# A change to a kernel

A Trainium2 kernel in Tile for eight cores. Each change is traced through the code before it is run; then its result is given, and at the end why.

## The inputs

From the reference program:

~~~python
kernel_name = 'mk_macaron_d1_jaxref_r8_2306fb'
~~~

The reference program's inputs, by name, type and shape, before any split over the cores:

~~~text
L0_attn_x: bfloat16 [1, 1024, 256]
L0_attn_w_qkv: bfloat16 [256, 768]
L0_attn_w_g: bfloat16 [256, 256]
L0_attn_w_proj: bfloat16 [256, 256]
L0_attn_gn_weight: bfloat16 [256]
L0_attn_gn_bias: bfloat16 [256]
L0_ffn_gate_w: bfloat16 [256, 768]
L0_ffn_up_w: bfloat16 [256, 768]
L0_ffn_down_w: bfloat16 [768, 256]
L0_ffn_gate_scale: bfloat16 [768]
L0_ffn_up_scale: bfloat16 [768]
L0_ffn_down_scale: bfloat16 [256]
~~~

## The kernel

This version passes the check below.

~~~python
import ml_dtypes
import numpy as np
import concourse.bass as bass
import concourse.tile as tile
from concourse import mybir
from concourse.libnrt import PhysicalAddress, get_dma_mask_from_physical, logical_to_physical_core_id
F32 = mybir.dt.float32
BF16 = mybir.dt.bfloat16
FP16 = mybir.dt.float16
I16 = mybir.dt.int16
ACTF = mybir.ActivationFunctionType
ALU = mybir.AluOpType
AX = mybir.AxisListType
ENG = mybir.EngineType
EPS = 1e-5
GROUPS = [list(range(8))]
SENDERS = [(1, 2), (3, 4, 5), (6, 7)]
def input_shard_spec():
    return {"L0_attn_x": (None, ("core_a", "core_b", "hbm"), None)}
def _core_tables():
    C, H, D, T = 256, 16, 16, 1024
    d = np.arange(C)
    j = d // 2
    dim_scale = (2.0 * j + 0.4 * C) / (1.4 * C)
    inv_freq = 1.0 / 10000.0 ** (2.0 * j / C)
    pos = np.arange(T, dtype=np.float64)[:, None]
    scale = dim_scale[None, :] ** (pos / 512.0)
    ang = inv_freq[None, :] * pos
    gamma = 1.0 - 2.0 ** (-5.0 - (d // D))
    dec = gamma[None, :] ** pos
    sgn = np.where(d % 2 == 0, -1.0, 1.0)[None, :]
    cos, sin = np.cos(ang) * scale, np.sin(ang) * scale * sgn
    qf, kf = dec * D ** -0.5, EPS / dec
    tab = np.concatenate([cos * kf, sin * kf, cos * qf, sin * qf], axis=1)
    earlier = np.zeros((8, 128, 7, 128))
    for r in range(8):
        for c in range(r):
            earlier[r, :, c] = np.eye(128)
    return tab.astype(ml_dtypes.bfloat16), earlier.reshape(8 * 128, 7 * 128).astype(ml_dtypes.bfloat16)
def _consts():
    p = np.arange(128)
    causal = (p[:, None] % 64 <= np.arange(64)[None, :]).astype(np.float64)
    same = (p[:, None] // 16 == p[None, :] // 16).astype(np.float64)
    pair = (p[:, None] // 32 == p[None, :] // 32).astype(np.float64)
    blk32 = ((p[:, None] % 32) // 16 == np.arange(32)[None, :] // 16).astype(np.float64)
    rest = np.concatenate([same, same / 16.0, pair, causal, blk32], axis=1)
    return np.eye(128).astype(ml_dtypes.bfloat16), rest.astype(ml_dtypes.bfloat16)
def kernel(tc, ins, outs):
    nc = tc.nc
    pid = nc.sync.partition_id()
    tab_np, earlier_np = _core_tables()
    id_np, rest_np = _consts()
    dram = dict(
        tab=nc.inline_tensor(tab_np, name="xpos_tab"),
        earlier=nc.inline_tensor(earlier_np, name="earlier_chunks"),
        ident=nc.inline_tensor(id_np, name="ident_mat"),
        rest=nc.inline_tensor(rest_np, name="const_mats"),
    )
    with (
        tc.sbuf_pool(name="sb", bufs=1) as sb,
        tc.psum_pool(name="ps", bufs=7) as ps,
        tc.psum_pool(name="pw", bufs=1) as pw,
        tc.manual_schedule(engines={ENG.PE, ENG.Activation, ENG.DVE, ENG.Pool, ENG.SP}),
    ):
        _body(tc, nc, ins, outs, pid, dram, sb, ps, pw)
def _body(tc, nc, ins, outs, pid, dram, sb, ps, pw):
    V, A, G, P, S = nc.vector, nc.scalar, nc.gpsimd, nc.tensor, nc.sync
    out = outs[0]
    x = ins["L0_attn_x"]
    def bank(shape, dt=F32, name="bank"):
        return ps.tile(shape, dt, tag="b", name=name)
    def t(shape, dt, name):
        return sb.tile(shape, dt, name=name)
    x_sb = t([128, 256], BF16, "x_sb")
    S.dma_start(out=x_sb[:], in_=x[0])
    ident = t([128, 128], BF16, "ident")
    A.dma_start(out=ident[:], in_=dram["ident"][:, :])
    wg_r = t([128, 2, 768], BF16, "wg_r")
    wu_r = t([128, 2, 768], BF16, "wu_r")
    wd_r = t([128, 6, 256], BF16, "wd_r")
    gview = ins["L0_ffn_gate_w"][:, :].rearrange("(k p) i -> p k i", p=128)
    uview = ins["L0_ffn_up_w"][:, :].rearrange("(k p) i -> p k i", p=128)
    dview = ins["L0_ffn_down_w"][:, :].rearrange("(k p) o -> p k o", p=128)
    for h in range(2):
        s = slice(h * 384, (h + 1) * 384)
        S.dma_start(out=wg_r[:, :, s], in_=gview[:, :, s])
        S.dma_start(out=wu_r[:, :, s], in_=uview[:, :, s])
    for h in range(2):
        S.dma_start(out=wd_r[:, 3 * h:3 * h + 3, :], in_=dview[:, 3 * h:3 * h + 3, :])
    gnv = t([6, 128], BF16, "gnv")
    S.dma_start(out=gnv[0:2, :], in_=ins["L0_attn_gn_weight"][:].rearrange("(a b) -> a b", b=128))
    S.dma_start(out=gnv[2:4, :], in_=ins["L0_attn_gn_bias"][:].rearrange("(a b) -> a b", b=128))
    wqkv = t([128, 2, 768], BF16, "wqkv")
    qview = ins["L0_attn_w_qkv"][:, :].rearrange("(k p) i -> p k i", p=128)
    S.dma_start(out=wqkv[:, :, 512:768], in_=qview[:, :, 512:768])
    S.dma_start(out=wqkv[:, :, 0:512], in_=qview[:, :, 0:512])
    wpr = t([128, 2, 256], BF16, "wpr")
    S.dma_start(out=wpr[:], in_=ins["L0_attn_w_proj"][:, :].rearrange("(k p) i -> p k i", p=128))
    tab = t([128, 4, 256], BF16, "tab")
    S.dma_start(out=tab[:], in_=dram["tab"][bass.ds(pid * 128, 128), :].rearrange("p (a c) -> p a c", a=4))
    cst = t([128, 480], BF16, "cst")
    S.dma_start(out=cst[:], in_=dram["rest"][:, :])
    same16, blk16, pair = (cst[:, 128 * i:128 * i + 128] for i in range(3))
    causal, blk32 = cst[:, 384:448], cst[:, 448:480]
    wgt = t([128, 2, 256], BF16, "wgt")
    S.dma_start(out=wgt[:], in_=ins["L0_attn_w_g"][:, :].rearrange("(k p) i -> p k i", p=128))
    gs_b = t([128, 768], BF16, "gs_b")
    S.dma_start(out=gs_b[:], in_=ins["L0_ffn_gate_scale"][:].unsqueeze(0).broadcast_to([128, 768]))
    ds_b = t([128, 256], BF16, "ds_b")
    S.dma_start(out=ds_b[:], in_=ins["L0_ffn_down_scale"][:].unsqueeze(0).broadcast_to([128, 256]))
    mci = t([128, 7, 128], BF16, "mci")
    S.dma_start(out=mci[:], in_=dram["earlier"][bass.ds(pid * 128, 128), :].rearrange("p (c t) -> p c t", c=7))
    epst = t([128, 1], F32, "epst")
    V.memset(epst[:], EPS)
    warm = t([128, 512], BF16, "warm")
    V.memset(warm[:], 0.0)
    def eps_matrix(value, name):
        hi = float(np.asarray(value / 64, ml_dtypes.bfloat16))
        m = t([128, 128], BF16, name)
        for i, part in enumerate((hi, value / 64 - hi)):
            G.memset(m[64 * i:64 * i + 64, :], part)
        return m
    A.preload_act_table_set("abs_reciprocal_sqrt_and_small")
    vec = t([12, 128], BF16, "vec")
    G.dma_start(out=vec[0:6, :], in_=ins["L0_ffn_gate_scale"][:].rearrange("(a b) -> a b", b=128))
    G.dma_start(out=vec[6:12, :], in_=ins["L0_ffn_up_scale"][:].rearrange("(a b) -> a b", b=128))
    G.dma_start(out=gnv[4:6, :], in_=ins["L0_ffn_down_scale"][:].rearrange("(a b) -> a b", b=128))
    phalf = t([128, 1], F32, "phalf")
    G.memset(phalf[:], 0.5)
    meanm = t([128, 128], BF16, "meanm")
    G.memset(meanm[:], 1.0 / 256)
    ones = t([128, 128], BF16, "ones")
    G.memset(ones[:], 1.0)
    v_eo = t([128, 544], BF16, "v_eo")
    V.memset(v_eo[:], 0.0)
    k_eo = t([128, 544], BF16, "k_eo")
    V.memset(k_eo[:], 0.0)
    eps1, eps2 = eps_matrix(EPS, "eps1"), eps_matrix(EPS * EPS, "eps2")
    allx = []
    for h, ranks in enumerate(SENDERS):
        a = t([128, len(ranks), 256], BF16, f"allx{h}")
        allx.append(a)
    for a in allx[:2]:
        G.memset(a[:], 0.0)
    wps = pw.tile([128, 512], F32, name="wps")
    def keep_warm(n, cols=512):
        for _ in range(n):
            P.matmul(wps[:, 0:cols], lhsT=warm[:, 0:128], rhs=warm[:, 0:cols], start=True, stop=True)
    def eo(tile_):
        v = tile_[:].rearrange("p (e x) -> p e x", e=2)[:, :, 0:256]
        return v.rearrange("p e (i z) -> p e i z", z=32)[:, :, :, 0:16]
    def by_parity(ap):
        return ap.rearrange("p (i e d) -> p e i d", e=2, d=16)
    Q0 = 2.0 ** -8 * (1 + 2.0 ** -13)
    BIG = 1.5 * 2.0 ** 30
    wg_q = t([128, 2, 768], FP16, "wg_q")
    wu_q = t([128, 2, 768], FP16, "wu_q")
    wd_q = t([128, 6, 256], FP16, "wd_q")
    def q1(dst, src, eng):
        if eng is A:
            A.mul(dst, src, Q0)
        elif eng is G:
            G.tensor_scalar(dst, src, Q0, 1.0, ALU.mult, ALU.mult)
        else:
            V.tensor_scalar(dst, src, Q0, None, ALU.mult)
    def q2(dst, eng=V):
        hi = dst.bitcast(I16)
        eng.tensor_scalar(hi, hi, BIG, BIG, ALU.add, ALU.subtract)
    h0, h1 = slice(0, 384), slice(384, 768)
    keep_warm(7)
    st1 = t([128, 6], F32, "st1")
    V.bn_stats(st1[:], x_sb[:])
    mv1 = t([128, 2], F32, "mv1")
    V.bn_aggr(mv1[:], st1[:])
    rs1 = t([128, 1], F32, "rs1")
    A.activation(rs1[:], mv1[:, 1:2], ACTF.Abs_reciprocal_sqrt, bias=epst[:])
    A.preload_act_table_set("silu_and_others")
    xc1 = t([128, 256], BF16, "xc1")
    V.tensor_scalar(xc1[:], x_sb[:], mv1[:, 0:1], None, ALU.subtract)
    xn1 = t([128, 256], BF16, "xn1")
    V.tensor_scalar(xn1[:], xc1[:], rs1[:], None, ALU.mult)
    def transposes(src, name):
        tp = bank([128, 2, 128], BF16, name)
        for m in range(2):
            P.transpose(tp[:, m, :], src[:, m * 128:(m + 1) * 128], ident[:])
        return tp
    q1(wg_q[:, :, h0], wg_r[:, :, h0], V)
    q2(wg_q[:, :, h0])
    xnp = transposes(xn1, "xnp")
    xT1 = t([128, 2, 128], BF16, "xT1")
    V.tensor_copy(xT1[:], xnp[:])
    vps = bank([128, 12], BF16, "vps")
    P.transpose(vps[:], vec[:], ident[:12, :12])
    xcp = transposes(xc1, "xcp")
    xcT = t([128, 2, 128], BF16, "xcT")
    A.copy(xcT[:], xcp[:])
    keep_warm(1, 128)
    def proj(i, w, xT, name):
        p = bank([128, 128], name=f"{name}{i}")
        for k in range(2):
            P.matmul(p[:], lhsT=w[:, k, i * 128:(i + 1) * 128], rhs=xT[:, k, :], start=k == 0, stop=k == 1)
        return p
    def act_gate(i, pg, sg):
        A.activation(sg[:, i, :], pg[:], ACTF.Silu, scale=vecs[:, i:i + 1])
    def fuse(i, pu, sg, fT):
        V.scalar_tensor_tensor(fT[:, i, :], pu[:], vecs[:, 6 + i:7 + i], sg[:, i, :], op0=ALU.mult, op1=ALU.mult)
    fT1 = t([128, 6, 128], BF16, "fT1")
    sg1 = t([128, 6, 128], BF16, "sg1")
    acc1 = bank([128, 2, 128], name="acc1")
    def down_T(i):
        for m in range(2):
            P.matmul(
                acc1[:, m, :], lhsT=wd_q[:, i, m * 128:(m + 1) * 128], rhs=fT1[:, i, :],
                start=i == 0 and m == 0, stop=i == 5 and m == 1,
            )
    d0, d1 = wd_q[:, 0:3, :], wd_q[:, 3:6, :]
    q1(wu_q[:, :, h0], wu_r[:, :, h0], V)
    vecs = t([128, 14], F32, "vecs")
    V.tensor_scalar(vecs[:, 0:12], vps[:], 256.0, None, ALU.mult)
    q2(wu_q[:, :, h0])
    q1(wg_q[:, :, h1], wg_r[:, :, h1], G)
    q1(wu_q[:, :, h1], wu_r[:, :, h1], V)
    q2(wg_q[:, :, h1])
    q1(d0, wd_r[:, 0:3, :], G)
    q1(d1, wd_r[:, 3:6, :], G)
    gps = bank([128, 6], BF16, "gps")
    gns = t([128, 4], F32, "gns")
    pus = t([128, 2, 128], BF16, "pus")
    pg = [proj(i, wg_q, xT1, "pg") for i in range(3)]
    for i in range(3):
        act_gate(i, pg[i], sg1)
    pu = [proj(i, wu_q, xT1, "pu") for i in range(3)]
    for j in (1, 2):
        A.mul(pus[:, j - 1, :], pu[j][:], vecs[:, 6 + j:7 + j])
    fuse(0, pu[0], sg1, fT1)
    q2(wu_q[:, :, h1])
    V.tensor_mul(fT1[:, 1:3, :], pus[:], sg1[:, 1:3, :])
    q2(d0)
    for i in range(3, 6):
        act_gate(i, proj(i, wg_q, xT1, "pg"), sg1)
        p = proj(i, wu_q, xT1, "pu")
        if i == 5:
            q2(d1)
        fuse(i, p, sg1, fT1)
    P.transpose(gps[:], gnv[:], ident[:6, :6])
    for i in range(6):
        down_T(i)
    A.copy(gns[:], gps[:, 0:4])
    A.mul(vecs[:, 12:14], gps[:, 4:6], 128.0)
    meanb = t([128, 256], BF16, "meanb")
    G.tensor_tensor(meanb[:], x_sb[:], xc1[:], op=ALU.subtract)
    G.memset(allx[2][:], 0.0)
    allu = t([128, 8, 64], BF16, "allu")
    exchange = tc.collective(replica_groups=GROUPS, shared_outs=[allu[:]], sems=1)
    cc = exchange.__enter__()
    (recv,) = cc.sems
    vw = wqkv[:, :, 512:768].rearrange("p k (h d) -> p k h d", d=16)
    vsum = t([128, 2, 16], F32, "vsum")
    vmean = t([128, 2, 16], F32, "vmean")
    def center_v(k):
        V.tensor_reduce(vsum[:, k], vw[:, k], axis=AX.X, op=ALU.add)
        G.tensor_scalar(vmean[:, k], vsum[:, k], -1.0 / 16, 1.0, ALU.mult, ALU.mult)
        G.tensor_tensor(vw[:, k], vw[:, k], vmean[:, k].unsqueeze(2).broadcast_to([128, 16, 16]), op=ALU.add)
    center_v(0)
    dsh = t([128, 256], BF16, "dsh")
    wds = t([128, 6, 256], BF16, "wds")
    wg2 = t([128, 2, 768], BF16, "wg2")
    gs2 = t([128, 768], BF16, "gs2")
    def fold(j):
        k, h = j % 2, slice(384 * (j // 2), 384 * (j // 2) + 384)
        G.tensor_tensor(wg2[:, k, h], wg_q[:, k, h], gs2[:, h], op=ALU.mult)
    def scale_down(i):
        V.scalar_tensor_tensor(
            wds[:, i, :], wd_q[:, i, :], vecs[:, 6 + i:7 + i], dsh[:], op0=ALU.mult, op1=ALU.mult
        )
    wprw = t([128, 2, 256], BF16, "wprw")
    wprb = t([128, 2, 256], BF16, "wprb")
    wcw = t([128, 2, 256], BF16, "wcw")
    wcb = t([128, 2, 256], BF16, "wcb")
    A.mul(wprw[:, 0, :], wpr[:, 0, :], gns[:, 0:1])
    wtp = bank([128, 2, 256], BF16, "wtp")
    for m in range(2):
        for k in range(2):
            P.transpose(wtp[:, m, k * 128:(k + 1) * 128], wpr[:, k, m * 128:(m + 1) * 128], ident[:])
    wprT = t([128, 2, 256], BF16, "wprT")
    A.copy(wprT[:], wtp[:])
    A.mul(wprw[:, 1, :], wpr[:, 1, :], gns[:, 1:2])
    xa = t([128, 2, 128], BF16, "xa")
    for m in range(2):
        V.scalar_tensor_tensor(
            xa[:, m, :], acc1[:, m, :], vecs[:, 12 + m:13 + m], xcT[:, m, :], op0=ALU.mult, op1=ALU.add
        )
    vcol = bank([128, 1], name="vcol")
    P.matmul(vcol[:], lhsT=eps2[:], rhs=ones[:, 0:1], start=True, stop=False)
    mps = bank([128, 128], name="mps")
    for m in range(2):
        P.matmul(mps[:], lhsT=meanm[:], rhs=xa[:, m, :], start=m == 0, stop=m == 1)
    center_v(1)
    keep_warm(1)
    xT2 = t([128, 2, 128], BF16, "xT2")
    for m in range(2):
        V.tensor_tensor(xT2[:, m], xa[:, m], mps[:], op=ALU.subtract)
    pmp = bank([128, 2], name="pmp")
    for k in range(2):
        for m in range(2):
            P.matmul(
                pmp[:, k:k + 1], lhsT=wprT[:, m, k * 128:(k + 1) * 128], rhs=meanm[:, 0:1],
                start=k == 0 and m == 0, stop=k == 1 and m == 1,
            )
    pmean = t([128, 2], F32, "pmean")
    A.copy(pmean[:], pmp[:])
    def center_proj(dst, k, c):
        V.tensor_scalar(
            dst[:, k, :], wpr[:, k, :], pmean[:, k:k + 1], gns[:, c:c + 1], ALU.subtract, ALU.mult
        )
    center_proj(wcw, 0, 0)
    kp = bank([128, 256], name="kp")
    for k in range(2):
        P.matmul(kp[:], lhsT=xT2[:, k, :], rhs=wqkv[:, k, 256:512], start=k == 0, stop=k == 1)
    sqe = t([128, 2, 128], BF16, "sqe")
    A.activation(sqe[:], xT2[:], ACTF.Square, scale=float((EPS / 256) ** 0.5))
    qp = bank([128, 256], name="qp")
    for k in range(2):
        P.matmul(qp[:], lhsT=xT2[:, k, :], rhs=wqkv[:, k, 0:256], start=k == 0, stop=k == 1)
    for k in range(2):
        P.matmul(vcol[:], lhsT=sqe[:, k, :], rhs=ones[:, 0:1], start=False, stop=k == 1)
    vp = bank([128, 256], name="vp")
    for k in range(2):
        P.matmul(vp[:], lhsT=xT2[:, k, :], rhs=wqkv[:, k, 512:768], start=k == 0, stop=k == 1)
    def swapped(ap):
        return ap.rearrange("p (a two) -> p a two", two=2)[:, :, ::-1]
    def pairs(ap):
        return ap.rearrange("p (a two) -> p a two", two=2)
    q_sb = t([128, 256], BF16, "q_sb")
    A.copy(q_sb[:], qp[:])
    gp = bank([128, 256], name="gp")
    for k in range(2):
        P.matmul(gp[:], lhsT=xT2[:, k, :], rhs=wgt[:, k, :], start=k == 0, stop=k == 1)
    keep_warm(1)
    kt1 = t([128, 256], BF16, "kt1")
    kt2 = t([128, 256], BF16, "kt2")
    V.tensor_mul(kt1[:], kp[:], tab[:, 0, :])
    rsq2 = t([128, 1], F32, "rsq2")
    V.reciprocal(rsq2[:], vcol[:])
    V.tensor_mul(pairs(kt2[:]), swapped(kp[:]), pairs(tab[:, 1, :]))
    rs2 = t([128, 1], F32, "rs2")
    G.tensor_scalar(dsh[:], ds_b[:], 128.0, 1.0, ALU.mult, ALU.mult)
    G.tensor_tensor(rs2[:], rsq2[:], phalf[:], op=ALU.pow)
    G.tensor_scalar(rs2[:], rs2[:], EPS ** 0.5, 1.0, ALU.mult, ALU.mult)
    qt1 = t([128, 256], BF16, "qt1")
    qt2 = t([128, 256], BF16, "qt2")
    V.tensor_mul(qt1[:], q_sb[:], tab[:, 2, :])
    V.tensor_add(eo(k_eo), by_parity(kt1[:]), by_parity(kt2[:]))
    A.mul(eo(v_eo), by_parity(vp[:]), rsq2[:])
    sgr = t([128, 256], BF16, "sgr")
    A.activation(sgr[:], gp[:], ACTF.Silu, scale=rs2[:])
    A.preload_act_table_set("abs_reciprocal_sqrt_and_small")
    def state(dst, rows):
        for i in range(4):
            for m in range(2):
                for e in range(2):
                    o = m * 128 + 32 * i
                    P.matmul(
                        dst[32 * i:32 * i + 32, m, :], lhsT=k_eo[rows, e * 256 + o:e * 256 + o + 32],
                        rhs=v_eo[rows, e * 256 + o:e * 256 + o + 32], start=e == 0, stop=e == 1,
                    )
    up = bank([128, 2, 32], name="up")
    state(up, slice(0, 128))
    ktp = bank([128, 2, 2, 128], BF16, "ktp")
    for e in range(2):
        for m in range(2):
            P.transpose(ktp[:, e, m, :], k_eo[:, e * 256 + m * 128:e * 256 + (m + 1) * 128], ident[:])
    ua = bank([128, 2, 32], name="ua")
    state(ua, slice(0, 64))
    V.tensor_mul(pairs(qt2[:]), swapped(q_sb[:]), pairs(tab[:, 3, :]))
    qrow = t([128, 256], BF16, "qrow")
    V.tensor_add(qrow[:], qt1[:], qt2[:])
    ub = t([128, 64], BF16, "ub")
    V.tensor_copy(ub[:].rearrange("p (m d) -> p m d", m=2), up[:])
    keT = t([128, 2, 2, 128], BF16, "keT")
    V.tensor_copy(keT[:], ktp[:])
    inc = cc.remote_dma_broadcast_einops(allu[:], ub[:], remote_sem=recv, repeat="R p f -> S p R f")
    cc.wait_inc(recv, inc, acquire=[allu[:]])
    exchange.__exit__(None, None, None)
    G.tensor_scalar(gs2[:], gs_b[:], 256.0, 1.0, ALU.mult, ALU.mult)
    uas = t([128, 2, 32], BF16, "uas")
    pbu = t([128, 2, 128], BF16, "pbu")
    qtp = transposes(qrow, "qtp")
    qT = t([128, 2, 128], BF16, "qT")
    V.tensor_copy(qT[:], qtp[:])
    V.tensor_copy(uas[:], ua[:])
    for m in range(2):
        G.tensor_tensor(
            pbu[:, m, :].rearrange("p (j d) -> p j d", j=4),
            uas[:, m, :].unsqueeze(1).broadcast_to([128, 4, 32]),
            same16.rearrange("p (j d) -> p j d", j=4), op=ALU.mult,
        )
    sgp = transposes(sgr, "sgp")
    sgT = t([128, 2, 128], BF16, "sgT")
    V.tensor_copy(sgT[:], sgp[:])
    center_proj(wcb, 0, 2)
    halves = [slice(0, 64), slice(64, 128)]
    var = [None, None]
    def variance_eps(h):
        var[h] = bank([128, 2, 64], name=f"var{h}")
        P.matmul(var[h][:], lhsT=eps2[:], rhs=ones[:], start=True, stop=False)
        for k in range(2):
            P.matmul(
                var[h][:], lhsT=ones[:], rhs=sqe[:, k, halves[h]].unsqueeze(1).broadcast_to([128, 2, 64]),
                start=False, stop=False,
            )
    variance_eps(0)
    variance_eps(1)
    scs = []
    for i in range(4):
        r = slice(32 * i, 32 * i + 32)
        sc = bank([128, 4, 64], name=f"sc{i}")
        for h in halves:
            for m in range(2):
                for e in range(2):
                    P.matmul(sc[h, 2 * m + e, :], lhsT=keT[r, e, m, h], rhs=qT[r, m, h], start=True, stop=True)
        scs.append(sc)
    cb = causal.unsqueeze(1).broadcast_to([128, 4, 64])
    scm = [t([128, 4, 64], BF16, f"scm{i}") for i in range(4)]
    scr = [None] + [t([128, 4, 64], BF16, f"scr{i}") for i in (1, 2, 3)]
    V.tensor_mul(scm[0][:], scs[0][:], cb)
    for i in (2, 1, 3):
        A.copy(scr[i][:], scs[i][:])
    for k in range(2):
        A.mul(wprb[:, k, :], wpr[:, k, :], gns[:, 2 + k:3 + k])
    G.tensor_tensor(scm[2][:], scr[2][:], cb, op=ALU.mult)
    fold(0)
    fold(1)
    fold(2)
    fold(3)
    gather = tc.collective(replica_groups=GROUPS, shared_outs=[a[:] for a in allx], sems=len(SENDERS))
    cc = gather.__enter__()
    wd5 = t([128, 256], BF16, "wd5")
    G.tensor_tensor(wd5[:], wd_q[:, 5, :], dsh[:], op=ALU.mult)
    G.tensor_scalar(wds[:, 5, :], wd5[:], vecs[:, 11:12], 1.0, ALU.mult, ALU.mult)
    pp = bank([128, 2, 32], name="pp")
    for c in range(7):
        P.matmul(pp[:], lhsT=mci[:, c, :], rhs=allu[:, c, :], start=c == 0, stop=c == 6)
    pb = t([128, 2, 128], BF16, "pb")
    V.tensor_mul(
        pb[:].rearrange("p m (j d) -> p m j d", j=4),
        pp[:].unsqueeze(2).broadcast_to([128, 2, 4, 32]),
        pair.rearrange("p (j d) -> p j d", j=4).unsqueeze(1).broadcast_to([128, 2, 4, 32]),
    )
    for i in (1, 3):
        V.tensor_mul(scm[i][:], scr[i][:], cb)
    center_proj(wcb, 1, 3)
    center_proj(wcw, 1, 1)
    def y_local(i, stop):
        for m in range(2):
            for e in range(2):
                o = m * 128 + 32 * i
                for h, rows in enumerate(halves):
                    P.matmul(
                        ys[h][32 * i:32 * i + 32, m, :], lhsT=v_eo[rows, e * 256 + o:e * 256 + o + 32],
                        rhs=scm[i][rows, 2 * m + e, :], start=False, stop=stop and m == 1 and e == 1,
                    )
    ys = [bank([128, 2, 64], name=f"y{h}") for h in range(2)]
    for h in range(2):
        for m in range(2):
            P.matmul(ys[h][:, m, :], lhsT=pb[:, m, :], rhs=qT[:, m, halves[h]], start=m == 0, stop=False)
    for m in range(2):
        P.matmul(ys[1][:, m, :], lhsT=pbu[:, m, :], rhs=qT[:, m, halves[1]], start=False, stop=False)
    for i in (0, 1, 2, 3):
        y_local(i, stop=True)
    x2T = bank([128, 2, 128], name="x2T")
    P.matmul(x2T[:], lhsT=ident[:], rhs=xT2[:], start=True, stop=False)
    ysq = [t([128, 2, 64], BF16, f"ysq{h}") for h in range(2)]
    ysw = [t([128, 2, 64], BF16, f"ysw{h}") for h in range(2)]
    for h, rows in enumerate(halves):
        A.activation(ysq[h][:], ys[h][:], ACTF.Square)
    for h, rows in enumerate(halves):
        V.tensor_mul(ysw[h][:], ys[h][:], sgT[:, :, rows])
    accR = [bank([128, 128], name=f"accR{c}") for c in range(2)]
    def rows_add(lhsT, w, stop=False):
        for c in range(2):
            P.matmul(accR[c][:], lhsT=lhsT, rhs=w[:, c * 128:(c + 1) * 128], start=False, stop=stop)
    def cols_add(w, rhs, rows=slice(0, 128), stop=False):
        for k in range(2):
            for m in range(2):
                P.matmul(
                    x2T[:, m, rows], lhsT=w[:, k, m * 128:(m + 1) * 128], rhs=rhs[:, k, :],
                    start=False, stop=stop and m == 1 and k == 1,
                )
    for c in range(2):
        P.matmul(accR[c][:], lhsT=xa[:, c, :], rhs=ident[:], start=True, stop=False)
        P.matmul(accR[c][:], lhsT=ident[:], rhs=meanb[:, c * 128:(c + 1) * 128], start=False, stop=False)
    for h in range(2):
        P.matmul(var[h][:], lhsT=blk16, rhs=ysq[h][:], start=False, stop=True)
    cols_add(wcb, sgT)
    for k in range(2):
        rows_add(sgT[:, k, :], wprb[:, k, :])
    rsg = [t([128, 2, 64], BF16, f"rsg{h}") for h in range(2)]
    og = [t([128, 2, 64], BF16, f"og{h}") for h in range(2)]
    for h in range(2):
        A.activation(rsg[h][:], var[h][:], ACTF.Abs_reciprocal_sqrt)
    for h in range(2):
        V.tensor_mul(og[h][:], ysw[h][:], rsg[h][:])
    scale_down(0)
    scale_down(1)
    for h, rows in enumerate(halves):
        cols_add(wcw, og[h], rows, stop=h == 1)
    var3 = [bank([128, 64], name=f"var3{h}") for h in range(2)]
    for h in range(2):
        P.matmul(var3[h][:], lhsT=eps1[:], rhs=ones[:, 0:64], start=True, stop=False)
    sq3 = [t([128, 2, 64], BF16, f"sq3{h}") for h in range(2)]
    for h, rows in enumerate(halves):
        A.activation(sq3[h][:], x2T[:, :, rows], ACTF.Square, scale=1.0 / 16)
    for h in range(2):
        for k in range(2):
            P.matmul(var3[h][:], lhsT=ones[:], rhs=sq3[h][:, k, :], start=False, stop=k == 1)
    for h, rows in enumerate(halves):
        for k in range(2):
            for c in range(2):
                P.matmul(
                    accR[c][rows, :], lhsT=og[h][:, k, :], rhs=wprw[:, k, c * 128:(c + 1) * 128],
                    start=False, stop=False,
                )
    rs3 = [t([128, 64], BF16, f"rs3{h}") for h in range(2)]
    for h in range(2):
        A.activation(rs3[h][:], var3[h][:], ACTF.Abs_reciprocal_sqrt)
    A.preload_act_table_set("silu_and_others")
    xT3 = t([128, 2, 128], BF16, "xT3")
    for h, rows in enumerate(halves):
        V.tensor_mul(xT3[:, :, rows], x2T[:, :, rows], rs3[h][:].unsqueeze(1).broadcast_to([128, 2, 64]))
    for i in (2, 3, 4):
        scale_down(i)
    fT2 = t([128, 6, 128], BF16, "fT2")
    sg2 = t([128, 6, 128], BF16, "sg2")
    PAIRS = [slice(2 * j, 2 * j + 2) for j in range(3)]
    def pair_proj(j, w, name):
        p = bank([128, 2, 128], name=f"{name}{j}")
        for i in range(2):
            c = slice(256 * j + 128 * i, 256 * j + 128 * i + 128)
            for k in range(2):
                P.matmul(p[:, i, :], lhsT=w[:, k, c], rhs=xT3[:, k, :], start=k == 0, stop=k == 1)
        return p
    def pair_gate(j, p):
        A.activation(sg2[:, PAIRS[j], :], p[:], ACTF.Silu)
    def pair_fuse(j, p):
        V.tensor_mul(fT2[:, PAIRS[j], :], p[:], sg2[:, PAIRS[j], :])
    def single_proj(i, w, dst):
        for k in range(2):
            P.matmul(dst, lhsT=w[:, k, i * 128:(i + 1) * 128], rhs=xT3[:, k, :], start=k == 0, stop=k == 1)
        return dst
    for j in range(2):
        pair_gate(j, pair_proj(j, wg2, "f2pg"))
    for j in range(2):
        pair_fuse(j, pair_proj(j, wu_q, "f2pu"))
    for i in (4, 5):
        p = single_proj(i, wg2, bank([128, 128], name=f"f2pg_{i}")[:])
        A.activation(sg2[:, i, :], p, ACTF.Silu)
    for i in (4, 5):
        p = single_proj(i, wu_q, bank([128, 128], name=f"f2pu_{i}")[:] if i == 4 else wps[:, 0:128])
        V.tensor_mul(fT2[:, i, :], p, sg2[:, i, :])
    for i in range(6):
        rows_add(fT2[:, i, :], wds[:, i, :], stop=i == 5)
    fin = t([128, 256], BF16, "fin")
    A.copy(fin[:, 0:128], accR[0][:])
    V.tensor_copy(fin[:, 128:256], accR[1][:])
    S.dma_start(out=out[0, 0:128, :], in_=fin[:])
    for arm in tc.SwitchCoreId([ENG.Pool], n=256):
        rank = arm.logical % 8
        first = arm.logical - rank
        def phys(r):
            return logical_to_physical_core_id(first + r, arm.node_id_4, trn_type="TRN2")
        def mask(r):
            return get_dma_mask_from_physical(phys(r), phys(0))
        if rank == 0:
            cc.wait_entry_barrier(synchronizes=[a[:] for a in allx])
            for h, ranks in enumerate(SENDERS):
                total = sum(bin(mask(r)).count("1") for r in ranks)
                cc.wait_inc(cc.sems[h], total, acquire=[allx[h][:]])
        else:
            pa = PhysicalAddress.from_phys(phys(0), node_id=arm.node_id_4)
            for h, ranks in enumerate(SENDERS):
                if rank in ranks:
                    cc.remote_dma(
                        allx[h][:, rank - ranks[0], :], fin[:], remote_sem=cc.sems[h], pid=pa.pnc,
                        routing_id=pa.rid, dma_engine_mask=mask(rank),
                    )
    gather.__exit__(None, None, None)
    for h, ranks in enumerate(SENDERS):
        rows = slice(128 * ranks[0], 128 * ranks[-1] + 128)
        S.dma_start(out=out[0, rows, :].rearrange("(r p) f -> p r f", p=128), in_=allx[h][:])
~~~

## The check

Each version is built for the chip and then run in the instruction-level simulator with its race detector on. The run must end, and the outputs must be finite and agree with the reference within bounds. A version can fail by a data race, a semaphore race, a deadlock, NaN or inf, wrong values, a read of memory that it has not written, or a refusal by the build. The simulator fills memory that was never written with NaN and refuses most reads of bytes that still belong to an earlier tile. Tile gives a tile its slot at its first write; tiles of one tag take their slots in the order in which the code first writes them, while other ready work may be reordered; a deadlock over slots is found when the kernel is built. The race detector takes semaphore waits and drains, with what follows from them, as order. Queue order serves between TensorE's matmuls and transposes, except in the row-tile case below; on another engine it does not order a compute instruction's write after an earlier compute instruction's read, whatever the distance. It also counts as data races, when nothing orders them, two engines on one PSUM bank and 32-partition quadrant, reads included; two matmuls from different row tiles of one tiling mode into one bank and quadrant; and two Pool instructions in which different Q7 cores both read or both write the same 16 partitions, the cores being counted from each operand's start partition. A wait on an engine's compute instruction covers its earlier compute instructions. Most reads of SBUF or PSUM bytes last written under another tensor's name are refused, padding included.

## Change 1, to the kernel above

~~~diff
--- before.py
+++ after.py
@@ -14,7 +14,7 @@
 ENG = mybir.EngineType
 EPS = 1e-5
 GROUPS = [list(range(8))]
-SENDERS = [(1, 2), (3, 4, 5), (6, 7)]
+SENDERS = [(1, 2), (3, 4), (5, 6), (7,)]
 def input_shard_spec():
     return {"L0_attn_x": (None, ("core_a", "core_b", "hbm"), None)}
 def _core_tables():
@@ -222,7 +222,7 @@
     q1(wu_q[:, :, h1], wu_r[:, :, h1], V)
     q2(wg_q[:, :, h1])
     q1(d0, wd_r[:, 0:3, :], G)
-    q1(d1, wd_r[:, 3:6, :], G)
+    q1(wd_q[:, 3:5, :], wd_r[:, 3:5, :], G)
     gps = bank([128, 6], BF16, "gps")
     gns = t([128, 4], F32, "gns")
     pus = t([128, 2, 128], BF16, "pus")
@@ -239,7 +239,9 @@
     for i in range(3, 6):
         act_gate(i, proj(i, wg_q, xT1, "pg"), sg1)
         p = proj(i, wu_q, xT1, "pu")
-        if i == 5:
+        if i == 3:
+            q1(wd_q[:, 5, :], wd_r[:, 5, :], A)
+        if i == 4:
             q2(d1)
         fuse(i, p, sg1, fT1)
     P.transpose(gps[:], gnv[:], ident[:6, :6])
@@ -249,7 +251,8 @@
     A.mul(vecs[:, 12:14], gps[:, 4:6], 128.0)
     meanb = t([128, 256], BF16, "meanb")
     G.tensor_tensor(meanb[:], x_sb[:], xc1[:], op=ALU.subtract)
-    G.memset(allx[2][:], 0.0)
+    for a in allx[2:]:
+        G.memset(a[:], 0.0)
     allu = t([128, 8, 64], BF16, "allu")
     exchange = tc.collective(replica_groups=GROUPS, shared_outs=[allu[:]], sems=1)
     cc = exchange.__enter__()
~~~

### Trace

1. The hunks in order.
 - `SENDERS` goes from three groups to four: (1,2), (3,4), (5,6), (7,). It sizes `allx`, `sems=len(SENDERS)`, the Pool arms and the final stores.
 - The Pool call on `d1` (blocks 3 to 5) becomes one on `wd_q[:, 3:5, :]`.
 - In the loop, ScalarE fills `wd_q[:, 5, :]` at i=3, and `q2(d1)` moves from i=5 to i=4.
 - The late memset of `allx[2]` becomes a loop over `allx[2:]`.

2. Shapes of the receive tiles. `a = t([128, len(ranks), 256], ...)` gives 2, 2, 2 and 1 blocks. That is 1024+1024+1024+512 = 3584 bytes per partition, and before it was 1024+1536+1024 = 3584. No growth. The names `allx0` to `allx3` are distinct.

3. Is each tile initialised on every core? `allx[:2]` covers 0 and 1, and `allx[2:]` covers 2 and 3, which now includes the new one. All four memsets precede `gather.__enter__()`, whose `shared_outs` lists all four. A non-zero rank receives nothing and stores these zeros. Without the loop, `allx3` would have been unwritten there; with it, each byte is written under its own name.

4. Could a peer's data land before the memset? The memsets sit on Pool before even the first collective. Rank 0 calls `wait_entry_barrier(synchronizes=[a[:] for a in allx])`, which spans all four tiles. The senders run inside the same collective, so the new tile gets the same entry ordering as the others.

5. Sender indices. Rank 1 uses h=0, index 0; rank 4 uses h=1, index 4-3=1; rank 5 uses h=2, index 0; rank 6 uses index 1; rank 7 uses h=3, index 0 in a one-block tile. Each rank from 1 to 7 is in exactly one group, so each sends once and no index exceeds its tile.

6. Semaphore counts. `total` sums the popcounts of `mask(r)` over the group, and each sender passes `dma_engine_mask=mask(rank)`. With b(r) as popcount, sems 0 to 3 receive b(1)+b(2), b(3)+b(4), b(5)+b(6) and b(7). Each wait asks the complete sum of its own semaphore, so no partial set of senders meets it. The Trainium skill's DMA page warns that only the full count means the data has landed; a full sum on a private semaphore respects that. `sems=4` gives index 3 a semaphore, and beside the earlier `sems=1` it is small against the 256 on the core, of which some are reserved.

7. Final stores. Rows are 128:384, 384:640, 640:896 and 896:1024. The last has r=1, so `(r p) f -> p r f` gives [128,1,256], which equals `allx[3][:]`. With `fin` on 0:128 the output is covered once. The stores follow `gather.__exit__`, and on rank 0 the acquire of `allx[3]` comes from `wait_inc`.

8. Who writes `wd_q` before `q2(d1)`? Pool writes blocks 3 and 4, ScalarE writes block 5 at i=3, and at i=4 VectorE reads and rewrites 3 to 5. Program order has both writers before the reader, and they are disjoint: elements 768 to 1279 and 1280 to 1535 per partition. Both read `wd_r` from the DMA of blocks 3 to 5. Tile's dependencies give VectorE a wait on both engines. Had `q2` stood ahead of the ScalarE write, it would have read block 5 before anything wrote it; it does not.

9. Does ScalarE give the same number? `A.mul(dst, src, Q0)` is an affine in fp32 with one rounding, written as FP16 to SBUF. Q0 = 2^-8(1+2^-13) fits fp32 exactly. Pool's form multiplies by Q0 and then by 1.0. The FP16 bits agree, so the BIG rounding to multiples of 128 agrees as well. The scalar page says copy-like functions stand in every table set, so the preloaded silu set remains valid.

10. Can the moved work close a cycle under the manual order? At i=3 ScalarE does gate 3, then the multiply, which needs only a DMA. VectorE does fuse 3, then `q2(d1)`, which waits on ScalarE's multiply and on Pool. Pool's queue to that point needs only DMAs and, later, `xc1`. TensorE's proj 4 and 5 need slots freed by gates and by fuses 0 to 3. None depends on `q2(d1)`. No edge returns.

11. Later readers: `down_T(3..5)`, `scale_down` and `wd5` all follow `q2(d1)`. `fuse` at i=5 loses only a preceding independent instruction.

12. The riskiest access is rank 7's write into `allx[3]`, closed by its memset before the entry barrier and by the b(7) wait on `cc.sems[3]`. The next is block 5 of `wd_q`, closed by the i=3 multiply standing before `q2` at i=4. No fault was found, so the forecast is a pass.

Verdict before the run: it passes the check (chance of passing: 93 in 100).

### Result

The version passed the check.

## Why change 1 passed

A near version read memory that it had not written, or went out of bounds:

~~~text
concourse.bass_interp.WorkerFailure: Worker process crashed during simulation: 2 (exit code 1), 3 (exit code 1)
Worker 2 raised RuntimeError: Attempt to read data for sbuf tensor allx3_168 (id: 33) accessed memory that's uninitialized
(The other workers' errors are in this exception's `raised`, and on stderr.)
~~~

From that version to this one:

~~~diff
--- before.py
+++ after.py
@@ -252,5 +252,6 @@
     meanb = t([128, 256], BF16, "meanb")
     G.tensor_tensor(meanb[:], x_sb[:], xc1[:], op=ALU.subtract)
-    G.memset(allx[2][:], 0.0)
+    for a in allx[2:]:
+        G.memset(a[:], 0.0)
     allu = t([128, 8, 64], BF16, "allu")
     exchange = tc.collective(replica_groups=GROUPS, shared_outs=[allu[:]], sems=1)
~~~

With `SENDERS` now four groups, `allx` gains a tile, `allx3`, of one block. Only rank 0 declares counts for the receive tiles. Ranks 1 to 7 send into rank 0 and receive nothing, yet the closing loop `S.dma_start(out=out[0, rows, :]..., in_=allx[h][:])` stands outside the `SwitchCoreId` arms, so every core reads all four tiles. Those reads need bytes written locally.

`for a in allx[:2]` clears tiles 0 and 1, and `for a in allx[2:]: G.memset(a[:], 0.0)` clears 2 and 3. The near version kept `G.memset(allx[2][:], 0.0)`. Worker 2 then stopped with "sbuf tensor allx3_168 ... accessed memory that's uninitialized", on a rank that nothing sends to. The reader is likely the closing store, the only local read of that tile; the message names no instruction. The rule is the check's own: a store's read of memory not written is refused.

On rank 0 the real data is protected separately. `synchronizes=[a[:] for a in allx]` covers the new tile, and `cc.wait_inc(..., acquire=[allx[h][:]])` makes the later store wait for that group's full mask count.

The quantisation move also holds. Pool writes blocks 3 and 4 of `wd_q`, ScalarE writes block 5 at i=3, and `q2(d1)` comes at i=4, after both.

On a chip. No chip run of this version is shown, and a pass in the simulator leaves that open.

The trace in hindsight. The forecast was right. Step 3 decided it: it names the loop over `allx[2:]` and says that without it `allx3` would be unwritten on non-zero ranks, which the near run's message confirms.

Step 10 is false in "slots freed by gates and by fuses 0 to 3". There is no fuse 1 or 2 in this FFN: `pu[1]` and `pu[2]` are read by `A.mul(pus[:, j - 1, :], pu[j][:], ...)`, so ScalarE frees those slots. The finding of no cycle survives, because those multiplies precede the new one on ScalarE.

The pass settles the doubts about the four semaphores and the moved `q2(d1)` for the simulator.

To carry over. When a change regroups receive tiles that every core stores but only one core receives, check that each tile in the new list is initialised locally, including where an existing memset names a fixed index.
